# A change to a kernel

A Trainium2 kernel in raw Bass. Each change is traced through the code before it is run; then its result is given, and at the end why.

## The inputs

From the reference program:

~~~python
kernel_name = 'mk_adaln_d2_jaxref_r8_2a34aa'
~~~

The reference program's inputs, by name, type and shape:

~~~text
L0_attn_x: float32 [4, 512, 128]
L0_attn_W_qkv: float32 [128, 384]
L0_attn_W_out: float32 [128, 128]
L0_ffn_w_router: float32 [128, 8]
L0_ffn_w1: float32 [8, 128, 512]
L0_ffn_b1: float32 [8, 512]
L0_ffn_w2: float32 [8, 512, 128]
L0_ffn_b2: float32 [8, 128]
L0_c: float32 [4, 128]
L0_wmod: float32 [128, 768]
L1_attn_Wqkv: float32 [128, 384]
L1_attn_Wproj: float32 [128, 128]
L1_attn_lambda_q1: float32 [64]
L1_attn_lambda_k1: float32 [64]
L1_attn_lambda_q2: float32 [64]
L1_attn_lambda_k2: float32 [64]
L1_ffn_gate_w: float32 [8, 128]
L1_ffn_w1: float32 [8, 448, 128]
L1_ffn_w2: float32 [8, 128, 448]
L1_ffn_w3: float32 [8, 448, 128]
L1_c: float32 [4, 128]
L1_wmod: float32 [128, 768]
~~~

## The kernel

This version passes the check below. Parts that the changes do not touch are left out, as marked.

~~~python
import math
from contextlib import ExitStack
import numpy as np
import concourse.bass as bass
from concourse import mybir
F32 = mybir.dt.float32
BF16 = mybir.dt.bfloat16
I32 = mybir.dt.int32
F16 = mybir.dt.float16
ALU = mybir.AluOpType
ACT = mybir.ActivationFunctionType
AX = mybir.AxisListType
P = 128
B, T, D = 4, 512, 128
NI = T // P
NT = B * NI
H0, HD = 16, 8
E = 8
F0, F1 = 512, 448
EPS = 1e-5
SHIFT_A, SCALE_A, GATE_A, SHIFT_B, SCALE_B, GATE_B = range(6)
class Chain:
    def __init__(self, eng, sem, base=0):
        self.eng, self.sem, self.base, self.n = eng, sem, base, 0
    def step(self, ins):
        self.n += 1
        ins.then_inc(self.sem, 1)
    def wait(self):
        self.eng.wait_ge(self.sem, self.base + self.n)
    def link(self, ins):
        self.step(ins)
        self.wait()
# ... lines 33 to 48 left out
    return tok.astype(np.float32), np.stack(feat, axis=1).astype(np.float32)
AHEAD = 4
# ... lines 51 to 54 left out
class Norm:
    def __init__(self, nc, sb, name, xn, buf, semaphore):
        self.nc, self.x, self.xn, self.minus_half = nc, sb["x"], xn, sb["minus_half"]
        self.stats = buf(name + "stats", [P, NT, 6])
        self.mv = buf(name + "mv", [P, NT, 2])
        self.veps = buf(name + "veps", [P, NT])
        self.rstd = buf(name + "rstd", [P, NT])
        self.line = buf(name + "line", [P, NT])
        self.var_ready, self.rstd_ready, self.line_ready, self.xn_ready = (
            semaphore(name + n) for n in ("var_ready", "rstd_ready", "line_ready", "xn_ready"))
    def variances(self, ch, b):
        for t in range(b * NI, (b + 1) * NI):
            ch.step(self.nc.vector.bn_stats(self.stats[:, t, :], self.x[:, t, :]))
        ch.wait()
        for t in range(b * NI, (b + 1) * NI):
            ch.step(self.nc.vector.bn_aggr(self.mv[:, t, :], self.stats[:, t, :]))
        ch.wait()
        self.nc.vector.tensor_scalar(self.veps[:, b * NI:(b + 1) * NI], self.mv[:, b * NI:(b + 1) * NI, 1], EPS, None,
                                     ALU.add).then_inc(self.var_ready, 1)
    def deviations(self, gp, b):
        gp.wait_ge(self.var_ready, b + 1)
        self.nc.gpsimd.tensor_tensor(self.rstd[:, b * NI:(b + 1) * NI], self.veps[:, b * NI:(b + 1) * NI],
                                     self.minus_half[:, 0:NI], ALU.pow).then_inc(self.rstd_ready, 1)
    def lines(self, ve, b):
        ve.wait_ge(self.rstd_ready, b + 1)
        self.nc.vector.scalar_tensor_tensor(self.line[:, b * NI:(b + 1) * NI], self.mv[:, b * NI:(b + 1) * NI, 0], -1.0,
                                            self.rstd[:, b * NI:(b + 1) * NI], ALU.mult, ALU.mult).then_inc(self.line_ready, 1)
    def normalise(self, ac, b):
        ac.wait_ge(self.line_ready, b + 1)
        for t in range(b * NI, (b + 1) * NI):
            last = self.nc.scalar.activation(self.xn[:, t, :], self.x[:, t, :], ACT.Identity, scale=self.rstd[:, t:t + 1],
                                             bias=self.line[:, t:t + 1])
# ... lines 87 to 95 stand in the diff
        self.S = S = most_tiles(K)
        def buf(name, shape, dt=F32):
            return enter(nc.sbuf_tensor(f"r_{name}{layer}", shape, dt))
        def semaphore(name):
            return taken(nc, sb, f"r_{name}{layer}")
        self.norm = Norm(nc, sb, "", xn, buf, semaphore)
        self.xn, self.h_t = xn, h_t
# ... lines 103 to 109 stand in the diff
        self.rest = buf("rest", [P, NT, E])
        self.second = buf("second", [P, NT])
# ... lines 112 to 115 left out
        self.both = buf("both", [P, NT, E], BF16)
# ... lines 117 to 132 left out
        self.eid = buf("eid", [1, S], I32)
        self.found = buf("found", [P, S])
# ... lines 135 to 141 stand in the diff
             "ranks_mm", "one_hot_ready", "slots_mm", "rows_ready", "weight_ready"))
    def shared_tail(self, ve):
        norm, nc = self.norm, self.nc
        for t in range(NT - 2, NT):
            last = nc.vector.tensor_scalar(self.xn[:, t, :], self.sb["x"][:, t, :], norm.mv[:, t, 0:1], norm.rstd[:, t:t + 1],
                                           ALU.subtract, ALU.mult)
        last.then_inc(self.tail_ready, 1)
    def choose(self, ve, ch, half):
        nc, t = self.nc, slice(half * HALF, (half + 1) * HALF)
        def wide(ap):
# ... lines 152 to 161 stand in the diff
        for k in range(self.K):
            if k:
                ch.link(nc.vector.scalar_tensor_tensor(self.rest[:, t], self.chosen[:, 0, t], MASKED, self.shifted[:, t],
                                                       ALU.mult, ALU.add))
# ... lines 166 to 205 left out
        nc, K, S = self.nc, self.K, self.S
# ... lines 207 to 223 left out
        nc, S = self.nc, self.S
# ... lines 225 to 228 left out
    def sources(self, ve, ch):
        nc, K, S = self.nc, self.K, self.S
# ... lines 231 to 233 left out
        if K == 2:
            ch.step(nc.vector.tensor_copy(self.found[:], slots[:, 0]))
            ch.wait()
            ch.link(nc.vector.tensor_tensor(self.found[:], self.found[:], slots[:, 1], ALU.add))
            found = self.found[:]
        nc.vector.tensor_scalar(self.source[:], found, -1.0, 0.0, ALU.add, ALU.max).then_inc(self.rows_ready, 1)
# ... lines 240 to 248 left out
    def normalise(self, ac, b):
# ... lines 250 to 252 left out
        ac.wait_ge(self.norm.line_ready, 1 if self.layer else B)
        for t in range(NT - NI, NT - 2):
# ... lines 255 to 277 stand in the diff
        self.nc.scalar.activation(self.h_t[:, b, :], self.ps[:, self.rows_bank[b], :], ACT.Identity, scale=mod_t[:, self.layer, 1, 1, b:b + 1],
                                  bias=mod_t[:, self.layer, 1, 0, b:b + 1]).then_inc(self.ht_ready, 1)
    def rows_back(self, ac, b):
        ac.wait_ge(self.back_mm, b + 1)
        self.nc.scalar.copy(self.h[:, b * NI:(b + 1) * NI, :].rearrange("p i d -> p (i d)"), self.ps[:, self.back_bank[b], :]
                            ).then_inc(self.h_ready, 1)
# ... lines 284 to 289 left out
    def rows_t(self, pe, b):
        nc = self.nc
# ... lines 292 to 298 stand in the diff
        last.then_inc(self.ht_mm, 1)
    def logits(self, pe, b):
# ... lines 301 to 316 stand in the diff
                                       self.sb["ident"][:])
        last.then_inc(self.back_mm, 1)
    def ranks(self, pe, half):
        nc, member = self.nc, self.member
        below, ones = self.sb["below"], self.sb["ones"]
        pe.wait_ge(self.member_ready, half + 1)
        bank = self.ranks_bank[half]
# ... lines 324 to 338 left out
        nc, S = self.nc, self.S
# ... lines 340 to 350 left out
def phase_first(nc, dram, sb, ps, router, q_buffers):
    x_sb, PS, mod_t, gates, ident = sb["x"], ps, sb["mod_t"], sb["gates"], sb["ident"]
    with ExitStack() as ctx:
        def buf(name, shape, dt=F32):
            return ctx.enter_context(nc.sbuf_tensor(name, shape, dt))
        def semaphore(name):
            return taken(nc, sb, name)
# ... lines 358 to 372 left out
        xn = buf("xn", [P, NT, D])
        h_t = buf("h_t", [P, B, T])
# ... lines 375 to 387 left out
        norm = Norm(nc, sb, "n_", xn, buf, semaphore)
# ... lines 389 to 394 left out
        ht_mm, ht_ready = semaphore("ht_mm"), semaphore("ht_ready")
        q_mm, q_prod, q_rot, q_relu, q_exp, qf_ready = (semaphore(n) for n in (
            "q_mm", "q_prod", "q_rot", "q_relu", "q_exp", "qf_ready"))
        k_mm, k_prod, k_rot, k_relu, k_exp, kf_ready, v_ready = (semaphore(n) for n in (
# ... lines 399 to 460 left out
        def _(ve):
# ... lines 462 to 501 left out
            def residual(b):
                ve.wait_ge(out_mm, b + 1)
                xb = x_sb[:, b * NI:(b + 1) * NI, :]
                nc.vector.tensor_tensor(xb, xb, PS[:, 0, :].rearrange("p (i d) -> p i d", d=D), ALU.add).then_inc(x_ready, 1)
                ve.wait_ge(x_ready, b + 1)
                router.norm.variances(ch, b)
# ... lines 508 to 562 left out
        def _(ac):
# ... lines 564 to 567 left out
            def modulate(b):
                if b == 0:
                    ac.wait_ge(modt_ready, 1)
                ac.wait_ge(ht_mm, b + 1)
                nc.scalar.activation(h_t[:, b, :], PS[:, 6, :], ACT.Identity, scale=mod_t[:, 0, 0, 1, b:b + 1],
                                     bias=mod_t[:, 0, 0, 0, b:b + 1]).then_inc(ht_ready, 1)
# ... lines 574 to 633 left out
        def _(pe):
# ... lines 635 to 647 left out
            def rows_t(b):
                pe.wait_ge(norm.xn_ready, b + 1)
                if b >= 1:
                    pe.wait_ge(ht_ready, b)
                for i in range(NI):
                    last = nc.tensor.transpose(PS[:, 6, i * P:(i + 1) * P], xn[:, b * NI + i, :], ident[:])
                last.then_inc(ht_mm, 1)
            def products(b):
                pe.wait_ge(ht_ready, b + 1)
                if b >= 1:
                    pe.wait_ge(q_prod, 2 * b)
                nc.tensor.matmul(PS[:, 0, :], wq[:, 0, :], h_t[:, b, :], start=True, stop=True)
                nc.tensor.matmul(PS[:, 1, :], wq[:, 1, :], h_t[:, b, :], start=True, stop=True).then_inc(q_mm, 1)
                if b >= 1:
                    pe.wait_ge(k_prod, 2 * b)
                    pe.wait_ge(v_ready, b)
                for i in range(NI):
                    last = nc.tensor.matmul(kv_of[:, i, :], h_t[:, b, i * P:(i + 1) * P], wkv[:], start=True, stop=True)
                last.then_inc(k_mm, 1)
# ... lines 667 to 765 left out
def experts_programs(nc, dram, sb, ps, layer, router, ctx):
    K = layer + 1
    F = (F0, F1)[layer]
    FC = F // 4
    S = most_tiles(K)
    x_sb, PS, ident = sb["x"], ps, sb["ident"]
# ... lines 772 to 774 left out
    def buf(name, shape, dt=F32):
        return ctx.enter_context(nc.sbuf_tensor(name + L, shape, dt))
    def semaphore(name):
        return taken(nc, sb, name + L)
# ... lines 779 to 786 left out
    if layer:
        back = buf("f_back", [P, NT, K, D])
# ... lines 789 to 791 left out
    hg_in = [semaphore(f"f_hg_in{q}_") for q in range(AHEAD)]
# ... lines 793 to 801 left out
    back_in = [semaphore(f"f_back_in{b}_") for b in range(B)] if layer else None
# ... lines 803 to 825 left out
    def gpsimd(gp):
        def gather(s):
            if s >= AHEAD:
                gp.wait_ge(hgt_mm, s - AHEAD + 1)
            nc.gpsimd.indirect_dma_start(
                out=hg[s % AHEAD][:], out_offset=None, in_=h_rows[:, :],
                in_offset=bass.IndirectOffsetOnAxis(ap=source[:, s:s + 1], axis=0)).then_inc(hg_in[s % AHEAD], 16)
# ... lines 833 to 850 left out
            nc.clear_and_free_semaphores(sb["earlier"])
            sb["earlier"] = []
    def vector(ve):
        ch = Chain(ve, dve)
        ve.sem_inc(eid_ready, 1)
        def gates():
# ... lines 857 to 896 left out
        before, e = None, expert(0)
# ... lines 898 to 908 left out
        for b in range(B if layer else 0):
# ... lines 910 to 916 left out
            ub, xb = upd[:, b * NI:(b + 1) * NI, :], x_sb[:, b * NI:(b + 1) * NI, :]
# ... lines 918 to 921 left out
    def scalar(ac):
        def rows_t(s):
            ac.wait_ge(hgt_mm, s + 1)
            if s >= 2:
                ac.wait_ge(up_mm, s - 1)
            nc.scalar.copy(hgt[s % 2][:], PS[:, s % 2, 0:P]).then_inc(hgt_ready, 1)
# ... lines 928 to 967 left out
    def tensor(pe):
        w_up, w_down = sb["w_up"][layer], sb["w_down"][layer]
        def rows_t(s):
            pe.wait_ge(hg_in[s % AHEAD], 16 * (s // AHEAD + 1))
            if s >= 2:
                pe.wait_ge(hgt_ready, s - 1)
            nc.tensor.transpose(PS[:, s % 2, 0:P], hg[s % AHEAD][:], ident[:]).then_inc(hgt_mm, 1)
# ... lines 975 to 1002 left out
        before = None
# ... lines 1004 to 1013 left out
QH, KVH = 32, 8
JH = QH // KVH
GROUPS = B * KVH
NQ = T // P
# ... lines 1018 to 1020 left out
PARTS = 3
# ... lines 1022 to 1025 left out
RING = 4
LEAD = 3
MASKED = -3.0e38
MAX_GRANULES = [(15,), (14,), (13,), (12,), (11, 3), (10, 4), (9, 5), (8, 6), (7, 2, 1, 0)]
SLOTS = [(kb, tq) for kb in range(NQ) for tq in range(kb, NQ)]
FIRST = [SLOTS.index((kb, kb)) for kb in range(NQ)]
# ... lines 1032 to 1038 stand in the diff
    with ExitStack() as ctx:
        def buf(name, shape, dt=F32):
            return ctx.enter_context(nc.sbuf_tensor("a_" + name, shape, dt))
        def semaphore(name):
            return taken(nc, sb, "a_" + name)
# ... lines 1044 to 1056 left out
        wproj_b = buf("wproj_b", [P, B, D])
        xn = buf("xn", [P, NT, D])
        q_late = [buf(f"q_u{r}_", [ROWS + PARTS, 2, CQ, JH, TH], BF16) for r in range(2, RING)]
        k_late = [buf(f"k_u{r}_", [ROWS, CK, 2 * TG], BF16) for r in range(2, RING)]
        k_x = [buf(f"k_x{r}_", [96, T], BF16) for r in range(RING)]
# ... lines 1062 to 1071 left out
        at = [at_all[:, b, :] for b in range(B)]
        with ExitStack() as over:
            def first(name, shape, dt=F32):
                return over.enter_context(nc.sbuf_tensor("a_" + name, shape, dt))
            wqk = first("wqk", [P, 3 * D])
            h_t = [first(f"h_t{q}_", [P, T]) for q in range(2)]
            part = [first(f"part{q}_", [P, PARTS, 3, T], BF16) for q in range(2)]
            rest = [first(f"rest{q}_", [P, 3, T]) for q in range(2)]
            v_sb = [first(f"v_sb{q}_", [P, NI, D // 2]) for q in range(2)]
# ... lines 1081 to 1084 left out
        def second(name, shape):
            return ctx.enter_context(nc.sbuf_tensor(name, shape, F32))
        sb["w_up"][1] = [second(n, [P, E, F1]) for n in ("w1_1", "w3_1")]
        sb["w_down"][1] = second("w2_1", [P, E, 4, D])
        router = Router(nc, dram, sb, ps, 1, xn, at_all, xn, ctx.enter_context)
        rows_written = sb["y_out"]
        experts_sync, experts_gpsimd, experts_vector, experts_scalar, experts_tensor = experts_programs(
            nc, dram, sb, ps, 1, router, ctx)
# ... lines 1093 to 1098 stand in the diff
        hi_ready, rest_ready, mid_ready, lo_ready, v_ready = (semaphore(n) for n in (
            "hi_ready", "rest_ready", "mid_ready", "lo_ready", "v_ready"))
        parts_out = [semaphore(f"parts_out{b}_") for b in range(B)]
        stage_in = [semaphore(f"stage_in{r}_") for r in range(RING)]
        lam_sum, lam_exp, lam_mm, coef_ready, fills = (semaphore(n) for n in (
            "lam_sum", "lam_exp", "lam_mm", "coef_ready", "fills"))
        max_mm, max_done, max_step, mparts_ready, cut_done = (semaphore(n) for n in (
            "max_mm", "max_done", "max_step", "mparts_ready", "cut_done"))
        score_mm, exp_done, masked, pv_mm, o_copied, o_in, l_in = (semaphore(n) for n in (
# ... lines 1108 to 1113 left out
        late_mm, late_ready, late_at_mm, late_copied = (semaphore(n) for n in (
            "late_mm", "late_ready", "late_at_mm", "late_copied"))
        y_mm, y_ready, z_mm, upd_ready = (semaphore(n) for n in ("y_mm", "y_ready", "z_mm", "upd_ready"))
        areas = ((P, slice(0, 2)), (D // 2, slice(2, 3)))
        back = [at[b].rearrange("p (i d) -> p i d", i=NI) for b in range(B)]
        moved = [o_b[b // 2][:, b % 2, :].rearrange("p (i d) -> p i d", i=NI) for b in range(B)]
# ... lines 1120 to 1125 left out
        def y_t(b):
            return xn[:, b * NI:(b + 1) * NI, :]
        block = ctx.enter_context(nc.Block())
        @block.sync
        def _(sp):
            sp.dma_start(wqk[:], dram["wqkv1"]).then_inc(w_in, 16)
            sp.dma_start(wproj[:], dram["wproj"]).then_inc(w_in, 16)
            sp.dma_start(lams[:], dram["lams"]).then_inc(lam_in, 16)
            sp.dma_start(mask[:], dram["amask"]).then_inc(lam_in, 16)
            def write_part(b, n):
# ... lines 1136 to 1141 stand in the diff
                                 part[b % 2][:, n, half, :].rearrange("f (u t) -> f u t", t=TG)).then_inc(parts_out[b], 16)
# ... lines 1143 to 1151 stand in the diff
                if u >= RING:
                    g = 2 * (u - RING) + 1
                    sp.wait_ge(score_mm, NE * (g + 1))
                    sp.wait_ge(cut_done, g + 1)
                sp.dma_start(q_u[r][0:ROWS].rearrange("r g c j t -> r (g c j t)"),
                             dram["q_parts"][b, :, :, n].rearrange("a d g c t -> (a d) (g c t)").unsqueeze(1)
                             .to_broadcast([PARTS * HD, PARTS, CQ * 2 * TG])).then_inc(stage_in[r], 16)
# ... lines 1159 to 1163 left out
            def values(g):
                if g == 0:
                    sp.wait_ge(fills, RING + 2 * VR)
                if g % KVH == 0:
                    sp.wait_ge(parts_out[g // KVH], 16 * PARTS_DMAS)
                if g >= VR:
                    sp.wait_ge(pv_mm, NQ * (g - VR + 1))
# ... lines 1171 to 1254 left out
        def _(gp):
# ... lines 1256 to 1282 left out
            def causal(g, kb):
                gp.wait_ge(exp_done, NE * g + FIRST[kb] // 2 + 1)
# ... lines 1285 to 1287 left out
            def weighted(b, n):
                gp.wait_ge(o_in, 32 * (b + 1))
                gp.wait_ge(r_in, 32 * (b + 1))
                nc.gpsimd.tensor_tensor(o_b[b % 2][:, n, :], o_b[b % 2][:, n, :], r_w[b % 2][:, n, :], ALU.mult).then_inc(n_mul, 1)
            def difference(b):
                gp.wait_ge(n_mul, 2 * (b + 1))
                nc.gpsimd.tensor_tensor(at[b], o_b[b % 2][:, 0, :], o_b[b % 2][:, 1, :], ALU.add).then_inc(at_ready, 1)
            def rows_back(b):
                for i in range(NI):
# ... lines 1297 to 1306 stand in the diff
            rows_back(1)
            norm.deviations(gp, 0)
# ... lines 1309 to 1314 stand in the diff
            for r in range(VR):
                nc.gpsimd.memset(v_g[r][:], 0.0).then_inc(fills, 1)
                gp.wait_ge(fills, RING + 2 * r + 1)
                nc.gpsimd.memset(v_g[r][:, :, HD:HD + 1], 1.0).then_inc(fills, 1)
            gp.wait_ge(fills, RING + 2 * VR)
            lowest(1)
            cut_out(0)
            cut_out(1)
            split_maxima(0)
# ... lines 1324 to 1339 stand in the diff
                    gp.wait_ge(w_in, 2 * 16)
                    for b in range(B):
                        nc.gpsimd.tensor_tensor(wproj_b[:, b, :], wproj[:], gates[:, b, 1, 0, :], ALU.mult).then_inc(wproj_ready, 1)
                if g >= KVH:
                    b, n = g // KVH - 1, g % KVH - NORM_AT - 2
                    if 0 <= n < 2:
# ... lines 1346 to 1352 stand in the diff
            ch = Chain(ve, dve)
            def remainders(b):
                q = b % 2
                if b == 2:
                    ve.wait_ge(lo0_ready, 2)
                if b == 3:
                    ve.wait_ge(lo_ready, 2)
                for n, (rows, at_) in enumerate(areas):
                    ve.wait_ge(hi_ready, 2 * b + n + 1)
                    nc.vector.tensor_tensor(rest[q][0:rows, at_], PS[0:rows, 3 + at_.start:3 + at_.stop, :],
                                            part[q][0:rows, 0, at_], ALU.subtract).then_inc(rest_ready, 1)
            def scaled_rows(b):
                ve.wait_ge(back_in[b], 16 * NI)
                for i in range(NI):
                    t = b * NI + i
                    ch.step(nc.vector.scalar_tensor_tensor(moved[b][:, i, :], back[b][:, i, :], sb["gate0"][:, 0, t:t + 1],
                                                           gates[:, b, 0, 1, :], ALU.mult, ALU.mult))
            def added(b):
# ... lines 1371 to 1378 stand in the diff
                                                   ALU.subtract, ALU.mult)
                last.then_inc(tail_ready, 1)
# ... lines 1381 to 1385 left out
            def coefficients():
# ... lines 1387 to 1389 left out
                for j in range(JH):
                    rows = slice(32 * j, 32 * (j + 1))
                    if j % 2:
                        nc.vector.tensor_scalar(coef_p[rows], coef[rows, 0:1], LAMBDA_INIT, -(1.0 - LAMBDA_INIT),
                                                ALU.add, ALU.mult).then_inc(coef_ready, 1)
# ... lines 1395 to 1413 left out
            def factors(b):
                ve.wait_ge(l_in, 16 * JH * (b + 1))
                if b >= 1:
                    ve.wait_ge(r_out, 16 * b)
                count = heads(b)
                ch.link(nc.vector.reciprocal(r_b[:, 0:count], l_b[b % 2][:, 0:count]))
                nc.vector.tensor_scalar(r_b[:, 0:count], r_b[:, 0:count], coef_p[:], None, ALU.mult).then_inc(r_ready, 1)
            def late(n):
                ve.wait_ge(late_mm, n + 1)
                ch.link(nc.vector.reciprocal(late_r[:, n], late_rows[:, :, :, HD]))
                ch.link(nc.vector.tensor_tensor(late_r[:, n], late_r[:, n], coef_t[:].unsqueeze(1).to_broadcast([P, NQ, JH]), ALU.mult))
                ch.link(nc.vector.tensor_tensor(late_w[:, n].rearrange("p i j d -> p (i j) d"),
                                                PS[:, 0, :].rearrange("p (m r) -> p m r", r=32)[:, :, 0:HD],
                                                late_r[:, n].rearrange("p i j -> p (i j)").unsqueeze(2).to_broadcast([P, NQ * JH, HD]),
                                                ALU.mult))
                pair = late_w[:, n].rearrange("p i (h a) d -> p i h a d", a=2)
                nc.vector.tensor_tensor(late_a[:, :, n], pair[:, :, :, 0, :], pair[:, :, :, 1, :], ALU.add).then_inc(late_ready, 1)
            def last_batch():
# ... lines 1432 to 1434 left out
                for n in range(2):
                    ch.step(nc.vector.tensor_tensor(o_b[b % 2][rows, n, :], o_b[b % 2][rows, n, :], r_w[b % 2][rows, n, :], ALU.mult))
# ... lines 1437 to 1444 stand in the diff
            added(1)
            norm.lines(ve, 1)
            remainders(0)
            lowest_first()
            scaled_rows(2)
            added(2)
            norm.lines(ve, 2)
            scaled_rows(3)
            added(3)
            ve.wait_ge(lam_in, 2 * 16)
# ... lines 1455 to 1462 stand in the diff
            for a in range(NA):
                maximum(1, a)
            remainders(3)
            coefficients()
            def rows_copied(b):
                ve.wait_ge(y_mm, b + 1)
                nc.vector.tensor_copy(y_t(b), PS[:, Y_BANK[b], :].rearrange("p (i d) -> p i d", i=NI)).then_inc(y_ready, 1)
# ... lines 1470 to 1476 stand in the diff
                if g >= KVH and g % KVH == NORM_AT:
                    factors(g // KVH - 1)
                for ahead in range(2 if g == 0 else LEAD, LEAD + 1):
                    for a in range(NA):
# ... lines 1481 to 1503 stand in the diff
            router.shared_tail(ve)
            router.places(ve, ch, 0)
# ... lines 1506 to 1513 left out
        def _(ac):
            def rows_t(b):
                q = b % 2
                ac.wait_ge(ht_mm, b + 1)
                if b >= 2:
                    ac.wait_ge(v_mm, b - 1)
                nc.scalar.activation(h_t[q][:].rearrange("f (p i) -> f i p", i=NI), PS[:, 7, :].rearrange("f (i p) -> f i p", i=NI),
                                     ACT.Identity, scale=mod_t[:, 1, 0, 1, b:b + 1], bias=mod_t[:, 1, 0, 0, b:b + 1]
                                     ).then_inc(ht_ready, 1)
            def highest(b):
                q = b % 2
                if b >= 2:
                    ac.wait_ge(parts_out[b - 2], 16 * PARTS_DMAS)
                for mm, (rows, at_) in zip((q_mm, k_mm), areas):
                    ac.wait_ge(mm, b + 1)
                    nc.scalar.copy(part[q][0:rows, 0, at_], PS[0:rows, 3 + at_.start:3 + at_.stop, :]
                                   ).then_inc(hi_ready, 1)
                ac.wait_ge(v_mm, b + 1)
                nc.scalar.copy(v_sb[q][:], PS[:, 6, 0:NI * D // 2].rearrange("p (i d) -> p i d", i=NI)).then_inc(v_ready, 1)
            def middle(b):
                q = b % 2
                for n, (rows, at_) in enumerate(areas):
                    ac.wait_ge(rest_ready, 2 * b + n + 1)
                    nc.scalar.copy(part[q][0:rows, 1, at_], rest[q][0:rows, at_]).then_inc(mid_ready, 1)
# ... lines 1538 to 1556 left out
            def copy_rows(b):
                ac.wait_ge(y_mm, b + 1)
                nc.scalar.copy(y_t(b), PS[:, Y_BANK[b], :].rearrange("p (i d) -> p i d", i=NI)).then_inc(y_ready, 1)
# ... lines 1560 to 1564 left out
            rows_t(0)
            norm.normalise(ac, 1)
            highest(0)
            middle(0)
# ... lines 1569 to 1582 stand in the diff
                for e in range(NE):
                    exponentials(g, e)
                    if e == 1 and g >= 1:
                        copy_outputs(g - 1)
# ... lines 1587 to 1599 stand in the diff
            router.weights(ac)
            experts_scalar(ac)
        @block.tensor
        def _(pe):
            def transposed(b):
                q = b % 2
                pe.wait_ge(norm.xn_ready, b + 1)
                if b >= 1:
                    pe.wait_ge(ht_ready, b)
                else:
                    pe.wait_ge(tail_ready, 1)
# ... lines 1611 to 1626 stand in the diff
                    last = nc.tensor.matmul(PS[:, 6, i * (D // 2):(i + 1) * (D // 2)], h_t[q][:, i * P:(i + 1) * P], wv,
                                            start=True, stop=True)
                last.then_inc(v_mm, 1)
            def max_scores(g, a):
                r = g // 2 % RING
                if a == 0 and g % 2 == 0:
                    pe.wait_ge(stage_in[r], 16 * STAGE_DMAS * (g // 2 // RING + 1))
                if NA * g + a >= 3:
                    pe.wait_ge(max_done, NA * g + a - 2)
# ... lines 1636 to 1643 left out
            def scores(g, e):
# ... lines 1645 to 1647 left out
                if NE * g + e >= 2:
                    pe.wait_ge(exp_done, NE * g + e - 1)
# ... lines 1650 to 1654 left out
            def values(g, kb):
                pe.wait_ge(masked, NQ * g + kb + 1)
                pe.wait_ge(exp_done, NE * g + (FIRST[kb] + NQ - kb - 1) // 2 + 1)
                if kb == 0:
# ... lines 1659 to 1661 left out
                for j in range(JH):
                    last = nc.tensor.matmul(PS[32 * j:32 * (j + 1), 7, kb * P:].rearrange("p (q f) -> p q f", f=P), v_g[g % VR][:, kb, :],
# ... lines 1664 to 1682 stand in the diff
            pe.wait_ge(coef_ready, JH)
            pe.wait_ge(v_ready, B)
            pe.wait_ge(rest_ready, 2 * B)
            pe.wait_ge(fills, RING + 2 * VR)
            def late_transposed(n):
                pe.wait_ge(o_copied, GROUPS - LATE + n + 1)
                if n >= 1:
# ... lines 1690 to 1697 stand in the diff
            def late_features():
                first_row = 2 * HD * heads(B - 1)
                pe.wait_ge(late_ready, LATE)
                for i in range(NQ):
                    last = nc.tensor.matmul(PS[first_row:P, 3, i * P:(i + 1) * P],
                                            late_a[:, i].rearrange("p n h d -> p (n h d)"), ident[:], start=True, stop=True,
                                            tile_position=(0, first_row))
                last.then_inc(late_at_mm, 1)
            def first_projection(b):
                pe.wait_ge(at_ready, b + 1)
                if b == 2:
# ... lines 1709 to 1715 stand in the diff
                last.then_inc(y_mm, 1)
            def second_projection(b):
                pe.wait_ge(y_ready, b + 1)
# ... lines 1719 to 1727 stand in the diff
                def rows(*which):
                    if g == 0:
                        for a in which:
                            for n in (2 * a, 2 * a + 1):
                                max_scores(2 + n // NA, n % NA)
                    elif g + LEAD < GROUPS:
                        for a in which:
                            max_scores(g + LEAD, a)
# ... lines 1736 to 1738 left out
                rows(1)
                if g >= 1:
# ... lines 1741 to 1769 stand in the diff
                if g >= GROUPS - 3:
# ... lines 1771 to 1785 stand in the diff
            router.back(pe, 3)
            router.ranks(pe, 1)
            router.slots(pe)
            experts_tensor(pe)
def build(nc, dram):
    with ExitStack() as ctx:
        def keep(name, shape, dt=F32):
            return ctx.enter_context(nc.sbuf_tensor(name, shape, dt))
        sb = {
            "x": keep("x_sb", [P, NT, D]),
            "gates": keep("gates", [P, B, 2, 2, D]),
            "mod_t": keep("mod_t", [P, 2, 2, 2, B]),
            "ident": keep("ident", [P, P]),
            "minus_half": keep("minus_half", [P, NI]),
# ... lines 1800 to 1815 left out
        ps = ctx.enter_context(nc.psum_tensor("banks", [P, 8, 512], F32))
        sb["w_up"], sb["w_down"] = [None, None], [None, None]
        with ExitStack() as inner:
            def now(name, shape):
                return inner.enter_context(nc.sbuf_tensor(name, shape, F32))
# ... lines 1821 to 1880 left out
    dram = {k: nc.dram_tensor(f"in_{k}", v.shape, mybir.dt.from_np(v.dtype), kind="ExternalInput").ap()
            for k, v in arrays.items()}
    for k, shape in SCRATCH.items():
        dram[k] = nc.dram_tensor(f"scratch_{k}", shape, BF16 if k in SPLIT else F32).ap()
# ... lines 1885 to 1888 left out
~~~

## The check

Each version is built for the chip and then run in the instruction-level simulator with its race detector on. The run must end, and the outputs must be finite and agree with the reference within bounds. A version can fail by a data race, a semaphore race, a deadlock, NaN or inf, wrong values, a read of memory that it has not written, or a refusal by the build. The simulator fills memory that was never written with NaN and refuses most reads of bytes that still belong to an earlier tile.

## Change 1, to the kernel above

~~~diff
--- before.py
+++ after.py
@@ -87,9 +87,9 @@
         last.then_inc(self.xn_ready, 1)
 HALF = 2 * NI
 class Router:
-    ROWS_T, BACK = ((2, 2, 2, 2), (1, 2, 4, 1)), ((3, 3, 3, 2), (1, 2, 4, 1))
-    LOGITS = ((1, 1, 7, 7), (1, 2, 7, 7))
-    RANKS, SLOTS = ((4, 5), (5, 6)), (6, 3)
+    ROWS_T, BACK = ((2, 2, 2, 2), (2, 5, 6, 4)), ((3, 3, 3, 2), (2, 5, 6, 4))
+    LOGITS = ((1, 1, 7, 7), (7, 7, 7, 7))
+    RANKS, SLOTS = ((4, 5), (3, 0)), (6, 1)
     def __init__(self, nc, dram, sb, ps, layer, xn, h_t, h, enter):
         self.nc, self.dram, self.sb, self.ps, self.layer = nc, dram, sb, ps, layer
         self.K = K = layer + 1
@@ -103,7 +103,6 @@
         self.h = h if layer else buf("h", [P, NT, D])
         self.rows_bank, self.back_bank, self.logits_bank = self.ROWS_T[layer], self.BACK[layer], self.LOGITS[layer]
         self.ranks_bank, self.slots_bank = self.RANKS[layer], self.SLOTS[layer]
-        self.early = buf("early", [P, HALF, E]) if layer else None
         self.top = buf("top", [P, NT])
         self.shifted = buf("shifted", [P, NT, E])
         self.weight = buf("weight", [P, NT, E])
@@ -135,7 +134,6 @@
         self.free = buf("free", [P, S])
         self.source = buf("source", [P, S], I32)
         self.home = buf("home", [P, S], I32) if K == 2 else sb["home0"]
-        self.logits_out = semaphore("logits_out") if layer else None
         (self.tail_ready, self.ht_mm, self.ht_ready, self.logits_mm, self.back_mm, self.h_ready, self.h_out, self.member_ready,
          self.ranks_mm, self.one_hot_ready, self.slots_mm, self.rows_ready, self.weight_ready) = (semaphore(n) for n in (
              "tail_ready", "ht_mm", "ht_ready", "logits_mm", "back_mm", "h_ready", "h_out", "member_ready",
@@ -152,10 +150,8 @@
             return ap.unsqueeze(2).to_broadcast([P, HALF, E])
         falling = self.sb["falling"][:].unsqueeze(1).to_broadcast([P, HALF, E])
         ve.wait_ge(self.logits_mm, 2 * half + 2)
-        logits = self.ps[:, self.logits_bank[2 * half], 0:HALF * E].rearrange("p (t e) -> p t e", e=E)
-        if self.layer and not half:
-            ve.wait_ge(self.logits_out, 2)
-            logits = self.early[:]
+        at = half * HALF * E if self.layer else 0
+        logits = self.ps[:, self.logits_bank[2 * half], at:at + HALF * E].rearrange("p (t e) -> p t e", e=E)
         ch.link(nc.vector.tensor_reduce(self.top[:, t], logits, AX.X, ALU.max))
         ch.link(nc.vector.tensor_tensor(self.shifted[:, t], logits, wide(self.top[:, t]), ALU.subtract))
         left = self.shifted
@@ -255,23 +251,12 @@
             last = self.nc.scalar.activation(self.xn[:, t, :], self.sb["x"][:, t, :], ACT.Identity, scale=self.norm.rstd[:, t:t + 1],
                                              bias=self.norm.line[:, t:t + 1])
         last.then_inc(self.norm.xn_ready, 1)
-    def early_rows(self, gp, b):
-        self.norm.deviations(gp, b)
-        gp.wait_ge(self.norm.rstd_ready, b + 1)
+    def early_rows(self, ve, b):
+        ve.wait_ge(self.norm.rstd_ready, b + 1)
         for t in range(b * NI, (b + 1) * NI):
-            last = self.nc.gpsimd.tensor_scalar(self.xn[:, t, :], self.sb["x"][:, t, :], self.norm.mv[:, t, 0:1],
+            last = self.nc.vector.tensor_scalar(self.xn[:, t, :], self.sb["x"][:, t, :], self.norm.mv[:, t, 0:1],
                                                 self.norm.rstd[:, t:t + 1], ALU.subtract, ALU.mult)
         last.then_inc(self.norm.xn_ready, 1)
-    def early_modulate(self, ve, b):
-        ve.wait_ge(self.ht_mm, b + 1)
-        mod_t = self.sb["mod_t"]
-        self.nc.vector.tensor_scalar(self.h_t[:, b, :], self.ps[:, self.rows_bank[b], :], mod_t[:, self.layer, 1, 1, b:b + 1],
-                                     mod_t[:, self.layer, 1, 0, b:b + 1], ALU.mult, ALU.add).then_inc(self.ht_ready, 1)
-    def early_logits(self, ve, b):
-        ve.wait_ge(self.logits_mm, b + 1)
-        self.nc.vector.tensor_copy(self.early[:, b * NI:(b + 1) * NI, :],
-                                   self.ps[:, self.logits_bank[b], 0:NI * E].rearrange("p (t e) -> p t e", e=E)
-                                   ).then_inc(self.logits_out, 1)
     def modulate(self, ac, b):
         ac.wait_ge(self.ht_mm, b + 1)
         mod_t = self.sb["mod_t"]
@@ -292,7 +277,7 @@
         pe.wait_ge(self.norm.xn_ready, b + 1)
         if b == B - 1:
             pe.wait_ge(self.tail_ready, 1)
-        if b >= 1:
+        if b >= 1 and not self.layer:
             pe.wait_ge(self.ht_ready, b)
         for i in range(NI):
             last = nc.tensor.transpose(self.ps[:, self.rows_bank[b], i * P:(i + 1) * P], self.xn[:, b * NI + i, :], self.sb["ident"][:])
@@ -301,16 +286,13 @@
         nc, bank = self.nc, self.logits_bank[b]
         pe.wait_ge(self.ht_ready, b + 1)
         for i in range(NI):
-            t = (0 if self.layer and b < 2 else b % 2 * NI) + i
+            t = (b if self.layer else b % 2) * NI + i
             last = nc.tensor.matmul(self.ps[:, bank, t * E:(t + 1) * E], self.h_t[:, b, i * P:(i + 1) * P],
                                     self.sb["router"][:, self.layer, :], start=True, stop=True)
         last.then_inc(self.logits_mm, 1)
     def back(self, pe, b):
         nc = self.nc
-        if self.layer:
-            if b < 2:
-                pe.wait_ge(self.logits_out, b + 1)
-        elif 1 <= b < B - 1:
+        if not self.layer and 1 <= b < B - 1:
             pe.wait_ge(self.h_ready, b)
         for i in range(NI):
             last = nc.tensor.transpose(self.ps[:, self.back_bank[b], i * P:(i + 1) * P], self.h_t[:, b, i * P:(i + 1) * P],
@@ -1032,7 +1014,7 @@
 NA, NE = len(MAX_GRANULES), len(SLOTS) // 2
 NORM_AT = 2
 LATE = 4
-Y_BANK = (1, 2, 0, 1)
+Y_BANK, Z_BANK = (1, 2, 0, 1), (1, 2, 1, 1)
 VR = 3
 def phase_last(nc, dram, sb, ps):
     x_sb, mod_t, gates, PS, ident = sb["x"], sb["mod_t"], sb["gates"], ps, sb["ident"]
@@ -1093,6 +1075,7 @@
         dve = semaphore("dve")
         w_in, lam_in, wproj_ready = (semaphore(n) for n in ("w_in", "lam_in", "wproj_ready"))
         back_in = [semaphore(f"back_in{b}_") for b in range(B)]
+        row_in = [semaphore(f"row_in{i}_") for i in range(NI)]
         moved_ready, tail_ready, lo0_ready = (semaphore(n) for n in ("moved_ready", "tail_ready", "lo0_ready"))
         norm = Norm(nc, sb, "", xn, buf, semaphore)
         ht_mm, ht_ready, q_mm, k_mm, v_mm = (semaphore(n) for n in ("ht_mm", "ht_ready", "q_mm", "k_mm", "v_mm"))
@@ -1136,6 +1119,8 @@
                 ready, of = (hi_ready, mid_ready, lo_ready)[n], b
                 if n == PARTS - 1:
                     ready, of = (lo_ready, b - 1) if b else (lo0_ready, 0)
+                    sp.wait_ge(v_ready, b + 1)
+                    sp.dma_start(dram["v_rows"][b].rearrange("(i p) d -> p i d", p=P), v_sb[b % 2][:]).then_inc(parts_out[b], 16)
                 sp.wait_ge(ready, 2 * of + 1)
                 for half in range(2):
                     sp.dma_start(dram["q_parts"][b, n, :, :, :, half * 16:(half + 1) * 16, :].rearrange("d u g c t -> c d (u g) t"),
@@ -1143,9 +1128,6 @@
                 sp.wait_ge(ready, 2 * of + 2)
                 sp.dma_start(dram["k_parts"][b, n].rearrange("d u c t -> c d u t"), part[b % 2][0:D // 2, n, 2, :]
                              ).then_inc(parts_out[b], 16)
-                if n == PARTS - 1:
-                    sp.wait_ge(v_ready, b + 1)
-                    sp.dma_start(dram["v_rows"][b].rearrange("(i p) d -> p i d", p=P), v_sb[b % 2][:]).then_inc(parts_out[b], 16)
             def stage(u):
                 b, n, r = u // PER_B, u % PER_B, u % RING
                 sp.wait_ge(parts_out[b], 16 * PARTS_DMAS)
@@ -1297,10 +1279,7 @@
                     t = b * NI + i
                     nc.gpsimd.indirect_dma_start(
                         out=back[b][:, i, :], out_offset=None, in_=dram["back_rows"][0:most_tiles(1) * P, :],
-                        in_offset=bass.IndirectOffsetOnAxis(ap=sb["home0"][:, t:t + 1], axis=0)).then_inc(back_in[b], 16)
-            for r in range(RING):
-                nc.gpsimd.memset(k_x[r][64:96, :], 1.0).then_inc(fills, 1)
-            gp.wait_ge(fills, RING)
+                        in_offset=bass.IndirectOffsetOnAxis(ap=sb["home0"][:, t:t + 1], axis=0)).then_inc(back_in[b] if b else row_in[i], 16)
             for landed, count in rows_written:
                 gp.wait_ge(landed, count)
             rows_back(0)
@@ -1309,6 +1288,10 @@
             rows_back(2)
             norm.deviations(gp, 1)
             rows_back(3)
+            gp.wait_ge(norm.rstd_ready, 2)
+            for r in range(RING):
+                nc.gpsimd.memset(k_x[r][64:96, :], 1.0).then_inc(fills, 1)
+            gp.wait_ge(fills, RING)
             norm.deviations(gp, 2)
             norm.deviations(gp, 3)
             gp.wait_ge(norm.rstd_ready, B)
@@ -1324,16 +1307,16 @@
             lowest(2)
             split_maxima(1)
             for g in range(GROUPS):
+                if g == GROUPS - 1:
+                    router.norm.deviations(gp, 0)
                 causal(g, 0)
-                if g == GROUPS - 2:
-                    router.early_rows(gp, 0)
+                if g == GROUPS - 1:
+                    router.norm.deviations(gp, 1)
                 if g + 2 < GROUPS:
                     cut_out(g + 2)
                     split_maxima(g + 2)
                 for kb in range(1, NQ):
                     causal(g, kb)
-                    if g >= GROUPS - 2 and kb == NQ - 2:
-                        router.early_rows(gp, g - (GROUPS - 3))
                 if g == 1:
                     lowest(B - 1)
                 if g == 2:
@@ -1346,7 +1329,8 @@
                         weighted(b, n)
                     if n == 1:
                         difference(b)
-            router.norm.deviations(gp, B - 1)
+            router.norm.deviations(gp, 2)
+            router.norm.deviations(gp, 3)
             experts_gpsimd(gp)
         @block.vector
         def _(ve):
@@ -1371,8 +1355,20 @@
                 ch.wait()
                 xb = x_sb[:, b * NI:(b + 1) * NI, :]
                 nc.vector.tensor_tensor(xb, xb, moved[b], ALU.add).then_inc(moved_ready, 1)
-                ve.wait_ge(moved_ready, b + 1)
+                ve.wait_ge(moved_ready, b)
                 norm.variances(ch, b)
+            def first_rows():
+                for i in range(NI):
+                    ve.wait_ge(row_in[i], 16)
+                    ch.link(nc.vector.scalar_tensor_tensor(moved[0][:, i, :], back[0][:, i, :], sb["gate0"][:, 0, i:i + 1],
+                                                           gates[:, 0, 0, 1, :], ALU.mult, ALU.mult))
+                    ch.link(nc.vector.tensor_tensor(x_sb[:, i, :], x_sb[:, i, :], moved[0][:, i, :], ALU.add))
+                    ch.step(nc.vector.bn_stats(norm.stats[:, i, :], x_sb[:, i, :]))
+                ch.wait()
+                for i in range(NI):
+                    ch.step(nc.vector.bn_aggr(norm.mv[:, i, :], norm.stats[:, i, :]))
+                ch.wait()
+                nc.vector.tensor_scalar(norm.veps[:, 0:NI], norm.mv[:, 0:NI, 1], EPS, None, ALU.add).then_inc(norm.var_ready, 1)
             def shared_rows():
                 for t in (2, 3):
                     last = nc.vector.tensor_scalar(xn[:, t, :], x_sb[:, t, :], norm.mv[:, t, 0:1], norm.rstd[:, t:t + 1],
@@ -1437,8 +1433,7 @@
                 ch.wait()
                 ve.wait_ge(at_ready, B - 1)
                 nc.vector.tensor_tensor(at[b][rows, :], o_b[b % 2][rows, 0, :], o_b[b % 2][rows, 1, :], ALU.add).then_inc(at_ready, 1)
-            scaled_rows(0)
-            added(0)
+            first_rows()
             norm.lines(ve, 0)
             shared_rows()
             scaled_rows(1)
@@ -1455,8 +1450,8 @@
             ch.link(nc.vector.tensor_tensor(lprod[:], lams[:, 0:2, :], lams[:, 2:4, :], ALU.mult))
             nc.vector.tensor_reduce(lsum[:], lprod[:], AX.X, ALU.add).then_inc(lam_sum, 1)
             nc.vector.memset(one_row[:], 1.0).then_inc(lam_sum, 1)
+            remainders(1)
             norm.lines(ve, 3)
-            remainders(1)
             for a in range(NA):
                 maximum(0, a)
             remainders(2)
@@ -1470,7 +1465,7 @@
             def residual(b):
                 ve.wait_ge(z_mm, b + 1)
                 xb = x_sb[:, b * NI:(b + 1) * NI, :]
-                nc.vector.tensor_tensor(xb, xb, PS[:, Y_BANK[b], :].rearrange("p (i d) -> p i d", i=NI), ALU.add).then_inc(upd_ready, 1)
+                nc.vector.tensor_tensor(xb, xb, PS[:, Z_BANK[b], :].rearrange("p (i d) -> p i d", i=NI), ALU.add).then_inc(upd_ready, 1)
                 ve.wait_ge(upd_ready, b + 1)
                 router.norm.variances(ch, b)
             for g in range(GROUPS):
@@ -1481,23 +1476,21 @@
                         if g + ahead < GROUPS:
                             maximum(g + ahead, a)
             ve.wait_ge(coef_ready, JH)
+            factors(B - 1)
             rows_copied(0)
             rows_copied(1)
+            late(0)
             residual(0)
-            factors(B - 1)
-            late(0)
+            rows_copied(2)
             residual(1)
-            router.early_modulate(ve, 0)
-            rows_copied(2)
+            router.early_rows(ve, 0)
+            residual(2)
             late(1)
-            residual(2)
-            router.early_modulate(ve, 1)
-            router.early_logits(ve, 0)
-            router.early_logits(ve, 1)
+            router.early_rows(ve, 1)
             last_batch()
             late(2)
             late(3)
-            router.early_modulate(ve, 2)
+            router.early_rows(ve, 2)
             router.choose(ve, ch, 0)
             residual(3)
             router.norm.lines(ve, B - 1)
@@ -1569,14 +1562,14 @@
             rows_t(1)
             norm.normalise(ac, 2)
             highest(1)
+            rows_t(2)
             middle(1)
-            rows_t(2)
             norm.normalise(ac, 3)
+            highest(2)
             rows_t(3)
+            middle(2)
             ac.wait_ge(lam_sum, 2)
             nc.scalar.activation(lexp[:], lsum[:], ACT.Exp).then_inc(lam_exp, 1)
-            highest(2)
-            middle(2)
             highest(3)
             middle(3)
             for g in range(GROUPS):
@@ -1587,13 +1580,15 @@
                     if e == 2 and 1 <= g <= GROUPS - LATE:
                         outputs(g - 1)
             copy_outputs(GROUPS - 1)
-            router.rows_back(ac, 0)
-            router.rows_back(ac, 1)
+            router.modulate(ac, 0)
+            router.modulate(ac, 1)
             ac.wait_ge(late_at_mm, 1)
             last = B - 1
             nc.scalar.copy(at[last][2 * HD * heads(last):P, :], PS[2 * HD * heads(last):P, 3, :]).then_inc(late_copied, 1)
             copy_rows(last)
-            router.rows_back(ac, 2)
+            router.modulate(ac, 2)
+            for b in range(B - 1):
+                router.rows_back(ac, b)
             router.normalise(ac, B - 1)
             router.modulate(ac, B - 1)
             router.rows_back(ac, B - 1)
@@ -1611,16 +1606,21 @@
                 for i in range(NI):
                     last = nc.tensor.transpose(PS[:, 7, i * P:(i + 1) * P], xn[:, b * NI + i, :], ident[:])
                 last.then_inc(ht_mm, 1)
-            def products(b):
+            def query_products(b, n):
                 q = b % 2
-                pe.wait_ge(ht_ready, b + 1)
-                if b >= 1:
-                    pe.wait_ge(rest_ready, 2 * b)
-                for n in range(2):
-                    last = nc.tensor.matmul(PS[:, 3 + n, :], wqk[:, n * D:(n + 1) * D], h_t[q][:], start=True, stop=True)
-                last.then_inc(q_mm, 1)
+                if n == 0:
+                    pe.wait_ge(ht_ready, b + 1)
+                    if b >= 1:
+                        pe.wait_ge(rest_ready, 2 * b)
+                last = nc.tensor.matmul(PS[:, 3 + n, :], wqk[:, n * D:(n + 1) * D], h_t[q][:], start=True, stop=True)
+                if n == 1:
+                    last.then_inc(q_mm, 1)
+            def key_products(b):
+                q = b % 2
                 nc.tensor.matmul(PS[0:D // 2, 5, :], wqk[:, 2 * D:2 * D + D // 2], h_t[q][:], start=True, stop=True
                                  ).then_inc(k_mm, 1)
+            def value_products(b):
+                q = b % 2
                 if b >= 1:
                     pe.wait_ge(v_ready, b)
                 for i in range(NI):
@@ -1664,19 +1664,31 @@
                                             prob[g % 2][:, FIRST[kb]:FIRST[kb] + NQ - kb, j].rearrange("p q a b -> p q (a b)"),
                                             start=(kb == 0), stop=(kb == NQ - 1), tile_position=(0, 32 * j))
                 last.then_inc(pv_mm, 1)
+            def products(b):
+                query_products(b, 0)
+                query_products(b, 1)
+                key_products(b)
+                value_products(b)
+            def maxima_beside(g, b):
+                for a in range(NA):
+                    max_scores(g, a)
+                    if a == 2:
+                        query_products(b, 0)
+                    if a == 3:
+                        query_products(b, 1)
+                    if a == 4:
+                        key_products(b)
+                    if a == 5:
+                        value_products(b)
             transposed(0)
             pe.wait_ge(w_in, 2 * 16)
             products(0)
             transposed(1)
             products(1)
             transposed(2)
+            maxima_beside(0, 2)
             transposed(3)
-            for a in range(NA):
-                max_scores(0, a)
-            products(2)
-            for a in range(NA):
-                max_scores(1, a)
-            products(3)
+            maxima_beside(1, 3)
             pe.wait_ge(ht_ready, B)
             pe.wait_ge(lam_exp, 1)
             nc.tensor.matmul(PS[:, 7, 0:2], one_row[:], lexp[:], start=True, stop=True).then_inc(lam_mm, 1)
@@ -1690,8 +1702,6 @@
                     pe.wait_ge(late_ready, n)
                 if n == 1:
                     pe.wait_ge(y_ready, 3)
-                if n == 2:
-                    pe.wait_ge(upd_ready, 3)
                 for i in range(NQ):
                     last = nc.tensor.transpose(PS[:, 0, i * P:(i + 1) * P], o_sb[n % 2][:, i * P:(i + 1) * P], ident[:])
                 last.then_inc(late_mm, 1)
@@ -1709,7 +1719,7 @@
                     pe.wait_ge(late_ready, 1)
                 if b == B - 1:
                     pe.wait_ge(late_copied, 1)
-                    pe.wait_ge(router.h_ready, 1)
+                    pe.wait_ge(upd_ready, 3)
                 for i in range(NQ):
                     last = nc.tensor.matmul(PS[:, Y_BANK[b], i * D:(i + 1) * D], at[b][:, i * P:(i + 1) * P], wproj[:],
                                             start=True, stop=True)
@@ -1719,9 +1729,9 @@
                 if b == 0:
                     pe.wait_ge(wproj_ready, B)
                 if b == 2:
-                    pe.wait_ge(late_ready, 2)
+                    pe.wait_ge(upd_ready, 1)
                 for i in range(NQ):
-                    last = nc.tensor.matmul(PS[:, Y_BANK[b], i * D:(i + 1) * D], y_t(b)[:, i, :], wproj_b[:, b, :],
+                    last = nc.tensor.matmul(PS[:, Z_BANK[b], i * D:(i + 1) * D], y_t(b)[:, i, :], wproj_b[:, b, :],
                                             start=True, stop=True)
                 last.then_inc(z_mm, 1)
             for g in range(GROUPS):
@@ -1741,29 +1751,24 @@
                     for kb in range(1, NQ):
                         values(g - 1, kb)
                 rows(2)
-                if g == GROUPS - 3:
-                    pe.wait_ge(max_done, NA * GROUPS)
-                    first_projection(0)
                 if g == GROUPS - 2:
+                    second_projection(0)
                     second_projection(1)
                 if g == GROUPS - 1:
                     second_projection(2)
-                    router.rows_t(pe, 1)
-                    router.logits(pe, 0)
                 scores(g, 2)
                 rows(3, 4)
                 scores(g, 3)
                 rows(5)
                 values(g, 0)
                 if g == GROUPS - 3:
+                    pe.wait_ge(max_done, NA * GROUPS)
+                    first_projection(0)
                     first_projection(1)
-                    second_projection(0)
                 if g == GROUPS - 2:
-                    router.rows_t(pe, 0)
                     first_projection(2)
                 if g == GROUPS - 1:
-                    router.back(pe, 0)
-                    router.logits(pe, 1)
+                    router.rows_t(pe, 0)
                 rows(6)
                 scores(g, 4)
                 rows(7, 8)
@@ -1771,15 +1776,18 @@
                     late_transposed(g - (GROUPS - 3))
             for kb in range(1, NQ):
                 values(GROUPS - 1, kb)
+            router.rows_t(pe, 1)
+            late_transposed(3)
+            router.rows_t(pe, 2)
+            late_features()
+            router.logits(pe, 0)
+            router.logits(pe, 1)
+            first_projection(3)
+            router.back(pe, 0)
             router.back(pe, 1)
-            pe.wait_ge(exp_done, NE * GROUPS)
-            router.rows_t(pe, 2)
-            late_transposed(3)
-            late_features()
+            second_projection(3)
             router.logits(pe, 2)
-            first_projection(3)
             router.back(pe, 2)
-            second_projection(3)
             router.ranks(pe, 0)
             router.rows_t(pe, 3)
             router.logits(pe, 3)
~~~

### Trace

1. Hunks in order.
- `Router` tables: layer 1 gets ROWS_T and BACK (2,5,6,4), LOGITS (7,7,7,7), RANKS (3,0), SLOTS 1.
- `early` and `logits_out` go. `choose` reads PSUM at column `half * HALF * E`.
- `early_rows` moves to the vector engine. `early_modulate` and `early_logits` go.
- `rows_t` and `back` lose waits in layer 1. `logits` writes at `b * NI + i`.
- `Z_BANK` (1,2,1,1) and `row_in[0..3]` are new.
- `v_rows` is sent earlier in `write_part`.
- gpsimd: the `k_x` memsets go after deviations 1, and the router deviations move.
- vector: `first_rows`, `moved_ready` count b, a new tail order.
- scalar: a new order of rows_t, highest and middle, and `modulate` for 0..2.
- tensor: products split and interleaved with maxima, and the tail reordered.

2. Start of the vector stream. `row_in[i]` gets 16 from one gather and `ve.wait_ge(row_in[i], 16)` meets it. `back_in[0]` has no waiter left in the printed lines. `first_rows` never increments `moved_ready`, so `added(1)` brings it to 1 and waits for 1, and `added(3)` brings it to 3 and waits for 3. Each product and add is a `link`, and bn_stats follows a completed add. The counts agree.

3. Can the interleaved products deadlock? `maxima_beside(0, 2)`: `query_products(2, 0)` waits ht_ready 3 and rest_ready 4. Scalar does rows_t(2) before middle(1), and vector does remainders(1) before lines(3), so both arrive. Max index 3 waits max_done 1 from maximum(0,0), which follows lines(3); that needs rstd_ready 4, with no dependence on the maxima. highest(2) needs v_mm 3, given at a == 5. transposed(3) needs xn_ready 4, and normalise(3) stands before highest(2). For b=3, rest_ready 6 comes from remainders(2), whose hi_ready 6 comes from highest(2). No cycle.

4. Are banks 3..6 reused safely there? `query_products(b, 0)` waits `rest_ready >= 2 * b`, so both areas of b-1 were read, and the key product follows in queue order. `value_products` waits v_ready. These close.

5. `v_rows` before the last part: v_ready b+1 comes from highest(b), which waits only `parts_out[b-2]`. The number of DMAs is unchanged.

6. `k_x` memset of rows 64:96. It used to precede deviations(0) in the gpsimd stream, and so every `parts_out`. Now it comes only before deviations(2) and (3). Does a staging DMA write rows 64 up before it? `q_u[r][0:ROWS]` takes 24 rows three times, so ROWS is 72 and a write of k_x rows 0:ROWS could overlap 64:72. What else writes k_x and the sync order are in lines left out. If a part of batch 1 is sent before stage(0), highest(1) after normalise(2) orders it. This remains possible but not shown.

7. Late attention, banks 0..2. first_projection(0) and (1) write 1 and 2 after all maxima. second_projection(0) and (1) rewrite 1 and 2 after y_ready 1 and 2. second_projection(2) writes bank 1 after `upd_ready >= 1`, i.e. after residual(0) read it. first_projection(3) writes bank 1 after upd_ready 3. late_transposed(1) writes bank 0 after y_ready 3, and late_transposed(2) after late_ready 2; residual(2) no longer reads bank 0. Sound.

8. Vector tail order. factors(3) needs batch 3's outputs of groups 24..27, sent by g=28. residual(0) waits z_mm 1 (g=30), rows_copied(2) waits y_mm 3 (g=30), residual(2) waits z_mm 3 (g=31). early_rows(1) needs rstd_ready 2, given in gpsimd's last trip. late(2) needs late_mm 3. late(3) needs late_transposed(3), which stands before rows_t(2); early_rows(2) follows late(3). No cycle.

9. early_rows overwrites xn, which holds y_t. z_mm 1, 2, 3 were awaited by residual 0, 1, 2 first. mv and x are complete by the chain and upd_ready. rows_t(0) into bank 2 needs xn_ready 1, which follows residual(1), the last reader of bank 2.

10. The removed `exp_done` wait: rows_t(1) and (2) write banks 5 and 6, used by scores. `values(31, 3)` waits NE*31 + (9+0)//2 + 1 = 160, which is all exponentials. That line closes it. Late features into bank 3 are covered too.

11. modulate(b) writes at_all[b]: y_mm b+1 is ordered before it, and for b=3 scalar itself waited in copy_rows. back(0), (1), (2), (3) overwrite banks 2, 5, 6, 4 only after the logits of the same batch waited ht_ready. ranks(0) in bank 3 follows late_copied.

12. Bank 7. logits(0) writes it after late_transposed(3) waited o_copied 32, so the values outputs are out. Then logits(0) and (1) write columns 0..63. `choose(ve, ch, 0)` waits `logits_mm >= 2` and reads `self.ps[:, 7, 0:64]` twice, in the tensor_reduce and in the subtraction. Tensor goes on: first_projection(3), back(0), back(1), second_projection(3), logits(2) into bank 7 columns 64..95. What orders logits(2) after those reads? Its waits since logits(1) are ht_ready 3 (modulate(2), from rows_t(2), from early_rows(2), which stands before choose(0) on vector), y_ready 4 from scalar, and at_ready 4, upd_ready 3 and late_copied earlier. None comes from choose(0) or later. The first tensor wait that follows choose(0) is member_ready in ranks(0), after logits(2).

13. The columns are disjoint, so the values would survive in an address-wise model. But the Trainium skill's PSUM page says a TensorE write and a VectorE read of one bank and quadrant collide even at disjoint columns, and asks for guarding by bank. The code before kept halves apart: banks 1 and 2 copied out under `logits_out`, then 7; layer 0 still uses 1,1 against 7,7. The change loses both the separation and the wait.

14. Second half: choose(1) waits logits_mm 4, after which bank 7 has no writer shown before the experts. Ranks half 1 in bank 0 follows late(3); slots in bank 1 follows residual(3).

15. Weighing. Deadlock, counts and values all close. The unordered pair in bank 7, choose(0) reading against logits(2) writing, exists on every build and is a PSUM bank conflict that nothing orders. The k_x memset is a weaker candidate of the same kind. The forecast is a data race, with the doubt that the detector may look at bytes or at actual overlap only, since logits(2) probably comes well after the reads.

Verdict before the run: it fails with a data race (chance of passing: 40 in 100).

### Result

The version failed with a data race.

~~~text
PsumBankConflict: PSUM bank conflict (core 0): PE WRITE(banks) and the earlier DVE READ(banks) both use PSUM bank 7, partitions 0-31, and nothing orders them: the earlier instruction is DVE instruction #1451 and engine PE is only synchronized with DVE instructions through #1449.
Prior Instruction I-6718 : DVE TensorTensor wait:S[a_dve]>=100 out=[dt.float32@r_shifted1_set:[[128, 128], [1, 64]]] in=[dt.float32@banks_set+3584:[[4096, 128], [1, 64]], dt.float32@r_top1_set:[[16, 128], [1, 8], [0, 8]]] op=AluOpType.subtract  update:S[a_dve]++1
Current Instruction I-11722 :  PE Matmult wait:S[r_ht_ready1]>=3 out=[dt.float32@banks_set+3648:[[4096, 128], [1, 8]]] in=[dt.float32@router_set+8:[[16, 128], [1, 8]], dt.float32@a_at_set+1024:[[2048, 128], [1, 128]]] start_tensor_calc=True stop_tensor_calc=True tile_size=(128, 128) tile_position=(0, 0) 
~~~

## Trying a fix

Steps 12 and 13 found it. The Matmult waiting `r_ht_ready1` >= 3 is `logits(2)`: offset 3648 is bank 7, column 64. DVE #1451 is `choose(0)`'s subtraction over columns 0..63; PE is ordered only through #1449. A wait on `member_ready` 1, already used by `ranks(0)`, supplies the order.

~~~diff
--- before.py
+++ after.py
@@ -285,4 +285,6 @@
     def logits(self, pe, b):
         nc, bank = self.nc, self.logits_bank[b]
+        if self.layer and b == HALF // NI:
+            pe.wait_ge(self.member_ready, 1)
         pe.wait_ge(self.ht_ready, b + 1)
         for i in range(NI):
~~~

Both bank 7 reads in `choose(0)` are links, so the member result, which likely closes that work, comes after them. `choose(0)` needs only `logits_mm` 2, and `second_projection(3)` is already issued, so no cycle appears. Layer 0 keeps its waits. The second increment of `member_ready` needs `logits_mm` 4 and thus follows this wait. The main risks are the left-out source of `member_ready` and a later bank conflict that this one hid. Chance of passing: 86 in 100.

The patched version passed the check.

The run confirms that the wait orders both reads before `logits(2)` and brings no deadlock; nothing was run on a chip. The patch cures the fault. Where `member_ready` rises stands in left-out lines, as the forecast allowed with "likely". The wait may cover more of `choose(0)` than its reads of the bank, and `logits(2)` and `back(2)` then can no longer overlap that remainder. Everything in change 1 stays.

## Why change 1 failed

The rule comes from the Trainium skill's PSUM page: accesses of two engines to one bank and quadrant need an order, even at disjoint columns. Before change 1, layer 1 put the early logits in banks 1 and 2, copied them to `early` under `logits_out`, and used bank 7 only for the later half.

By the same page a chip raises `PSUM_COLLISION` and can return wrong data if the two overlap in time; not run.

The trace in hindsight. Steps 12 and 13 decided it. One statement on the way is false: step 5 says that `highest(b)` waits only `parts_out[b-2]`, but it also waits `q_mm`, `k_mm` and `v_mm` at `b + 1`. The products of batch b, which give those counts, do not wait for the parts of batch b, so the step's conclusion stands. The result settles step 15's doubt: the checker goes by bank and by order, not by bytes or actual overlap. Step 6 rested on left-out lines for what else writes `k_x` and the sync order. The patched version keeps that memset where change 1 put it, and no race was reported there. The closing remark that `logits(2)` "probably comes well after the reads" was a guess about time and remains open.

To carry over. When a change packs results into one PSUM bank that another engine reads in parts, check that each later TensorE write is ordered after the earlier reads of that bank in the same quadrant, even at disjoint columns.
